# Prologue rework: entity and item projections packed into one full-height operand, entity row sum batched seven blocks per matmul, column scores split in two, and startup order changed

A Trainium2 kernel in raw Bass, reviewed for correctness before it was run.

## The reference

~~~python
import numpy as np
import jax
import jax.numpy as jnp
def _softmax(x, axis=-1):
    return jax.nn.softmax(x, axis=axis)
def _gelu(x):
    return jax.nn.gelu(x, approximate=True)
def _silu(x):
    return jax.nn.silu(x)
def _sigmoid(x):
    return jax.nn.sigmoid(x)
def _layernorm(x, axis=-1, eps=1e-05):
    m = jnp.mean(x, axis=axis, keepdims=True)
    v = jnp.var(x, axis=axis, keepdims=True)
    return (x - m) / jnp.sqrt(v + eps)
def _scatter_add(tgt, idx, src, axis=0):
    return tgt.at[idx].add(src)
def _segment_sum(src, seg, n):
    return jax.ops.segment_sum(src, seg, n)
kernel_name = 'mk_adj_resnorm_d1_adj_r2_fb9445'
def setup_inputs(seed: int=0):
    np.random.seed(seed)
    _w = jnp.asarray
    def _rec_inputs():
        import jax
        import jax.numpy as jnp
        _gk = jax.random.key(seed)
        x = -9.806e-05 + 1 * jax.random.normal(jax.random.fold_in(_gk, 1), (4096, 64), jnp.float32)
        _w = (1.0 + jnp.arange(4096, dtype=jnp.float32)) ** (-0.5)
        _w = _w / _w.mean()
        _pij = jnp.clip(0.000488281 * _w[:, None] * _w[None, :], 0.0, 1.0)
        _a = jax.random.uniform(jax.random.fold_in(_gk, 2), (4096, 4096)) < _pij
        adj = _a.astype(jnp.int32)
        return (x, adj)
    x, adj = _rec_inputs()
    def _L0_gnn_setup():
        import jax, jax.numpy as jnp
        import numpy as np
        ALPHA = 0.2
        NEG_BIG = -9000000000000000.0
        key = jax.random.key(seed)
        k1, k2, k3, k4, k5 = jax.random.split(key, 5)
        N, M, F_in, F_out = (4096, 4096, 64, 64)
        item_embs = jax.random.normal(k1, (N, F_in), dtype=jnp.float32)
        entity_embs = jax.random.normal(k2, (M, F_in), dtype=jnp.float32)
        adj = jax.random.randint(k3, (N, M), 0, 2, dtype=jnp.int32)
        W = jax.random.normal(k4, (F_in, F_out), dtype=jnp.float32)
        a = jax.random.normal(k5, (2 * F_out, 1), dtype=jnp.float32)
        return {'item_embs': item_embs, 'entity_embs': entity_embs, 'adj': adj, 'W': W, 'a': a}
    _L0_gnn_all = _L0_gnn_setup()
    _L0_gnn_in = {k: v for k, v in _L0_gnn_all.items() if k in ('entity_embs', 'W', 'a')}
    del _L0_gnn_all
    return {'x': x, 'adj': adj, 'L0_gnn_entity_embs': _L0_gnn_in['entity_embs'], 'L0_gnn_W': _L0_gnn_in['W'], 'L0_gnn_a': _L0_gnn_in['a']}
def reference(x, adj, L0_gnn_entity_embs, L0_gnn_W, L0_gnn_a):
    import jax
    import jax.numpy as jnp
    def _L0_gnn_ref(item_embs, entity_embs, adj, W, a):
        import jax, jax.numpy as jnp
        import numpy as np
        ALPHA = 0.2
        NEG_BIG = -9000000000000000.0
        F_out = W.shape[1]
        Wh = item_embs @ W
        We = entity_embs @ W
        a1 = a[:F_out, 0]
        a2 = a[F_out:, 0]
        scores = (Wh @ a1)[:, None] + (We @ a2)[None, :]
        e = jnp.where(scores > 0, scores, ALPHA * scores)
        e = jnp.where(adj > 0, e, NEG_BIG)
        attention = jax.nn.softmax(e, axis=1)
        entity_emb_weighted = attention @ entity_embs
        h_prime = entity_emb_weighted + item_embs
        return jax.nn.elu(h_prime)
    x = _layernorm(x + _L0_gnn_ref(x, L0_gnn_entity_embs, adj, L0_gnn_W, L0_gnn_a), axis=-1)
    return x
_drawn_inputs = setup_inputs
def setup_inputs(seed=0):
    import zlib
    import numpy as np
    out = dict(_drawn_inputs(seed))
    spreads = {}
    factors = {}
    for name, (base, spread) in spreads.items():
        noise = np.random.default_rng([zlib.crc32(name.encode()), seed]).standard_normal(out[name].shape)
        drawn = base * np.exp(spread * noise) if base else spread * noise
        out[name] = jnp.asarray(drawn.astype(out[name].dtype))
    for name, factor in factors.items():
        out[name] = (out[name] * factor).astype(out[name].dtype)
    return out
~~~

## The kernel before

This version passed the check below.

~~~python
import numpy as np
import concourse.bass as bass
from concourse import mybir
from contextlib import ExitStack
P = 128
N, M, F = 4096, 4096, 64
SIZES = (4, 8, 8, 8, 4)
T = max(SIZES)
NG = len(SIZES)
TILE0 = [sum(SIZES[:g]) for g in range(NG)]
NT = N // P
NB = M // P
H = M // 2
HB = NB // 2
HALVES = [(g, f, t) for g in range(NG) for f in range(2) for t in range(SIZES[g])]
RING = 28
AHEAD = 4
SLOTS = 4
PARTS = 6
LAG = 4
FA = F + 1
ALPHA = 0.2
BIG = 8192.0
EPS = 1e-5
def attention_layernorm(nc, x, adj, ent, xT, entT, wT, aT, out):
    fp32, bf16, i32 = mybir.dt.float32, mybir.dt.bfloat16, mybir.dt.int32
    ALU, ACT, AX = mybir.AluOpType, mybir.ActivationFunctionType, mybir.AxisListType
    def rows(a, g):
        part = a[P * TILE0[g]:P * (TILE0[g] + SIZES[g]), :]
        return part.rearrange("(p t) m -> p t m", p=P)
    ctx = ExitStack()
    with ctx:
        def sb(name, shape, dt):
            return ctx.enter_context(nc.sbuf_tensor(name, shape, dt))
        def sem(name):
            return ctx.enter_context(nc.semaphore(name))
        mask = sb("mask", [P, RING, H], bf16)
        qn = sb("qn", [P, M], bf16)
        found = sb("found", [P, H], bf16)
        pb = sb("pb", [P, N], fp32)
        ent_sb = sb("ent_sb", [P, NB, FA], fp32)
        x_sb = sb("x_sb", [P, T, F], fp32)
        leaky = sb("leaky", [P, SLOTS, P * T], fp32)
        wts = sb("wts", [P, SLOTS, P * T], fp32)
        diag = sb("diag", [P, 2, T, P], bf16)
        ident = sb("ident", [P, P], bf16)
        wT_sb = sb("wT_sb", [F, F], fp32)
        aT_sb = sb("aT_sb", [F, 2], fp32)
        a_rep = sb("a_rep", [F, 2, P], fp32)
        wa_rep = sb("wa_rep", [F, 2, P], fp32)
        wa2_row = sb("wa2_row", [P, F], fp32)
        onesf = sb("onesf", [P, P], fp32)
        identf = sb("identf", [P, P], fp32)
        acc_sb = sb("acc_sb", [FA, P * T], fp32)
        qcol = sb("qcol", [P, NB], fp32)
        q_hi = sb("q_hi", [P, NB], fp32)
        q_lo = sb("q_lo", [P, NB], fp32)
        pcol = sb("pcol", [P, NT], fp32)
        qm = sb("qm", [P, 2], fp32)
        qg = sb("qg", [P, 2], fp32)
        margin = sb("margin", [P, 1], fp32)
        qabs = sb("qabs", [P, 1], fp32)
        qrange = sb("qrange", [P, 1], fp32)
        qmin_neg = sb("qmin_neg", [P, 1], fp32)
        qmin = sb("qmin", [P, 1], fp32)
        qinv = sb("qinv", [P, 1], fp32)
        qoff = sb("qoff", [P, 1], fp32)
        top = sb("top", [P, 2, NT], fp32)
        empty = sb("empty", [P, NT], fp32)
        st = sb("st", [P, 4, T], fp32)
        ent_sum = sb("ent_sum", [P, FA], fp32)
        h = sb("h", [P, T, FA], fp32)
        e = sb("e", [P, T, F], fp32)
        y = sb("y", [P, T, F], fp32)
        rinv = sb("rinv", [P, T], fp32)
        mean = sb("mean", [P, T], fp32)
        var = sb("var", [P, T], fp32)
        rstd = sb("rstd", [P, T], fp32)
        mhalf = sb("mhalf", [P, T], fp32)
        y_out = sb("y_out", [P, T, F], fp32)
        ent_wa2 = wts[:, 0:2, :].rearrange("p s (b f) -> p (s b) f", f=F)
        turned = mask[0:F, RING - 8:RING, :].rearrange("p t m -> p (t m)").bitcast(fp32)
        xT_sb, entT_sb = turned[:, 0:N], turned[:, N:N + M]
        X = [ctx.enter_context(nc.psum_tensor(f"X{i}", [P, P * T], fp32)) for i in range(3)]
        acc = [ctx.enter_context(nc.psum_tensor(f"acc{i}", [P, 512], fp32)) for i in range(2)]
        bank = [X[i][:, 512 * k:512 * k + 512] for i in range(3) for k in range(2)] + [a[:, :] for a in acc]
        w_in = sem("w_in")
        xT_in = sem("xT_in")
        entT_in = sem("entT_in")
        ent_in = sem("ent_in")
        adj_in = [sem(f"adj_in{i}") for i in range(AHEAD)]
        x_in = sem("x_in")
        out_done = sem("out_done")
        ident_done = sem("ident_done")
        const_done = sem("const_done")
        wa_mm = sem("wa_mm")
        wa_done = sem("wa_done")
        rep_done = sem("rep_done")
        qcol_step = sem("qcol_step")
        qmax_done = sem("qmax_done")
        q_all = sem("q_all")
        q_step = sem("q_step")
        q_parts = sem("q_parts")
        scale_done = sem("scale_done")
        q_mm = sem("q_mm")
        p_mm = sem("p_mm")
        q_lo_rows = sem("q_lo_rows")
        q_hi_rows = sem("q_hi_rows")
        p_rows = sem("p_rows")
        pcol_mm = sem("pcol_mm")
        pcol_done = sem("pcol_done")
        sum_mm = sem("sum_mm")
        sum_done = sem("sum_done")
        top_done = sem("top_done")
        mask_done = sem("mask_done")
        st_step = sem("st_step")
        diag_done = sem("diag_done")
        x_done = sem("x_done")
        leaky_done = sem("leaky_done")
        z_done = sem("z_done")
        w_done = sem("w_done")
        w_used = sem("w_used")
        acc_free = sem("acc_free")
        sums_done = sem("sums_done")
        sums_free = sem("sums_free")
        ep_step = sem("ep_step")
        rinv_done = sem("rinv_done")
        att_done = sem("att_done")
        elu_step = sem("elu_step")
        elu_done = sem("elu_done")
        y_done = sem("y_done")
        block = ctx.enter_context(nc.Block())
        SUMS = LAG + 3
        passes = []
        for g in range(NG):
            passes += [(g, b) for b in range(SUMS)] + [(g - 1, None)] * (g > 0) + [(g, b) for b in range(SUMS, NB)]
        passes.append((NG - 1, None))
        place = {at: n for n, at in enumerate(passes)}
        def slot(g, b):
            return X[place[g, b] % len(X)]
        def searched(g, b):
            return 0 if g + 1 == NG else -(-(b + 1) * 2 * SIZES[g + 1] // NB)
        qneg = top[:, 0, 0:NB]
        def sums_at(t):
            return slice(512 * (t // 4) + FA * (t % 4), 512 * (t // 4) + FA * (t % 4) + FA)
        def cols(g):
            return P * SIZES[g]
        def blocks_before(n):
            g, f, _ = HALVES[n]
            return NB * g + HB * (f + 1)
        def halves_before(g):
            return 2 * TILE0[g]
        @block.sync
        def _(sp):
            sp.dma_start(wT_sb[:, :], wT).then_inc(w_in, 16)
            sp.dma_start(aT_sb[:, :], aT).then_inc(w_in, 16)
            sp.dma_start(entT_sb, entT).then_inc(entT_in, 16)
            sp.dma_start(xT_sb, xT).then_inc(xT_in, 16)
            sp.dma_start(x_sb[:, 0:SIZES[0], :], rows(x, 0)).then_inc(x_in, 16)
            for g in range(NG):
                sp.wait_ge(y_done, g + 1)
                sp.dma_start(rows(out, g), y_out[:, 0:SIZES[g], :]).then_inc(out_done, 16)
                if g + 1 < NG:
                    sp.dma_start(x_sb[:, 0:SIZES[g + 1], :], rows(x, g + 1)).then_inc(x_in, 16)
            sp.wait_ge(out_done, 16 * NG)
        @block.gpsimd
        def _(pool):
            pool.memset(ident[:, :], 0.0).then_inc(ident_done, 1)
            pool.memset(identf[:, :], 0.0).then_inc(ident_done, 1)
            pool.wait_ge(ident_done, 2)
            pool.affine_select(out=identf[:, :], in_=identf[:, :], compare_op=ALU.not_equal, fill=1.0,
                               base=0, pattern=[[-1, P]], channel_multiplier=1).then_inc(ident_done, 1)
            pool.affine_select(out=ident[:, :], in_=ident[:, :], compare_op=ALU.not_equal, fill=1.0,
                               base=0, pattern=[[-1, P]], channel_multiplier=1).then_inc(ident_done, 1)
            def load(n):
                g, f, t = HALVES[n]
                if n == RING - 8:
                    pool.wait_ge(pcol_mm, 1)
                if n >= RING and (n == RING or blocks_before(n - RING) != blocks_before(n - RING - 1)):
                    pool.wait_ge(x_done, blocks_before(n - RING))
                if n >= AHEAD:
                    pool.wait_ge(mask_done, n - AHEAD + 1)
                pool.dma_start(mask[:, n % RING, :], rows(adj, g)[:, t, H * f:H * f + H]).then_inc(adj_in[n % AHEAD], 16)
            chained = [0]
            def chain(ins):
                chained[0] += 1
                ins.then_inc(ep_step, 1)
                pool.wait_ge(ep_step, chained[0])
            def add_up(total, src, n):
                width = F // 2
                while width:
                    to = e[:, 0:n, 0:width] if width > 1 else total[:, 0:n].unsqueeze(2)
                    chain(pool.tensor_tensor(to, src[:, 0:n, 0:width], src[:, 0:n, width:2 * width], ALU.add))
                    src, width = e, width // 2
            def finish(g, part):
                n = SIZES[g]
                y_g, e_g, x_gr = y[:, 0:n, :], e[:, 0:n, :], x_sb[:, 0:n, :]
                small = lambda a: a[:, 0:n]
                spread = lambda a: a[:, 0:n].unsqueeze(2).to_broadcast([P, n, F])
                if part == 0:
                    pool.wait_ge(rinv_done, g + 1)
                    pool.wait_ge(x_in, 16 * (g + 1))
                    chain(pool.tensor_tensor(y_g, h[:, 0:n, 0:F], spread(rinv), ALU.mult))
                    pool.tensor_tensor(y_g, y_g, x_gr, ALU.add).then_inc(att_done, 1)
                elif part == 1:
                    pool.wait_ge(elu_done, g + 1)
                    chain(pool.tensor_tensor(y_g, y_g, e_g, ALU.add))
                    chain(pool.tensor_tensor(y_g, y_g, x_gr, ALU.add))
                elif part == 2:
                    add_up(mean, y, n)
                    chain(pool.tensor_scalar(small(mean), small(mean), 1.0 / F, 0.0, ALU.mult, ALU.add))
                elif part == 3:
                    chain(pool.tensor_tensor(y_g, y_g, spread(mean), ALU.subtract))
                    chain(pool.tensor_tensor(e_g, y_g, y_g, ALU.mult))
                elif part == 4:
                    add_up(var, e, n)
                    chain(pool.tensor_scalar(small(var), small(var), 1.0 / F, EPS, ALU.mult, ALU.add))
                    chain(pool.tensor_tensor(small(rstd), small(var), small(mhalf), ALU.pow))
                else:
                    if g >= 1:
                        pool.wait_ge(out_done, 16 * g)
                    pool.tensor_tensor(y_out[:, 0:n, :], y_g, spread(rstd), ALU.mult).then_inc(y_done, 1)
            for n in range(AHEAD):
                load(n)
            pool.wait_ge(qmax_done, 2)
            pool.partition_all_reduce(qg[:, :], qm[:, :], P, bass.bass_isa.ReduceOp.max).then_inc(q_all, 1)
            parts = []
            for g in range(NG):
                first = halves_before(g + 2) + searched(g + 1, SUMS) - 1 + AHEAD if g + 2 < NG else len(HALVES)
                parts += [(first + (part and part + 1), g, part) for part in range(PARTS)]
            for n in range(AHEAD, len(HALVES)):
                load(n)
                while parts[0][0] == n:
                    finish(*parts.pop(0)[1:])
            for _, g, part in parts:
                finish(g, part)
        @block.scalar
        def _(act):
            act.dma_start(ent_sb[:, :, 0:F], ent.rearrange("(b p) f -> p b f", p=P)).then_inc(ent_in, 16)
            act.wait_ge(scale_done, 1)
            for c in range(4, 8):
                act.wait_ge(q_mm, c + 1)
                act.activation(qn[:, 512 * c:512 * c + 512], bank[c], ACT.Identity, bias=qoff[:, :],
                               scale=qinv[:, :]).then_inc(q_hi_rows, 1)
            for c in range(8):
                act.wait_ge(p_mm, c + 1)
                act.activation(pb[:, 512 * c:512 * c + 512], bank[c], ACT.Copy).then_inc(p_rows, 1)
            act.wait_ge(p_rows, 8)
            act.wait_ge(q_parts, 1)
            def weights(g, b, c):
                part = wts[:, c, 0:cols(g)]
                act.wait_ge(z_done, NB * g + b + 1)
                act.activation(part, part, ACT.Exp, bias=q_lo[:, bass.ds(b, 1)]).then_inc(w_done, 1)
            def relus(g, b, c):
                act.activation(leaky[:, c, 0:cols(g)], pb[:, P * TILE0[g]:P * TILE0[g] + cols(g)], ACT.Relu,
                               bias=q_hi[:, bass.ds(b, 1)], scale=1 - ALPHA).then_inc(leaky_done, 1)
            def elu(g):
                y_g, e_g = y[:, 0:SIZES[g], :], e[:, 0:SIZES[g], :]
                act.wait_ge(att_done, g + 1)
                act.activation(e_g, y_g, ACT.Relu, scale=-1.0).then_inc(elu_step, 1)
                act.wait_ge(elu_step, 2 * g + 1)
                act.activation(e_g, e_g, ACT.Exp, scale=-1.0).then_inc(elu_step, 1)
                act.activation(y_g, y_g, ACT.Relu)
                act.wait_ge(elu_step, 2 * g + 2)
                act.activation(e_g, e_g, ACT.Copy, bias=-1.0).then_inc(elu_done, 1)
            def turns(g, first, last):
                with act.Fori(first, last) as v:
                    for c in range(SLOTS):
                        weights(g, SLOTS * v + c - SLOTS, c)
                        relus(g, SLOTS * v + c, c)
            for g in range(NG):
                for c in range(SLOTS):
                    if g:
                        weights(g - 1, NB - SLOTS + c, c)
                    relus(g, c, c)
                turns(g, 1, 3)
                if g:
                    elu(g - 1)
                turns(g, 3, NB // SLOTS)
            for c in range(SLOTS):
                weights(NG - 1, NB - SLOTS + c, c)
            elu(NG - 1)
        @block.vector
        def _(dve):
            dve.memset(onesf[:, :], 1.0).then_inc(const_done, 1)
            dve.memset(mhalf[:, :], -0.5)
            dve.memset(ent_sb[:, :, F:FA], 1.0).then_inc(const_done, 1)
            dve.wait_ge(const_done, 1)
            dve.wait_ge(w_in, 32)
            dve.tensor_tensor(a_rep[:, :, :], onesf[0:F, :].unsqueeze(1).to_broadcast([F, 2, P]),
                              aT_sb[:, :].unsqueeze(2).to_broadcast([F, 2, P]), ALU.mult).then_inc(rep_done, 1)
            dve.wait_ge(wa_mm, 1)
            dve.tensor_copy(wa_rep[:, :, :].rearrange("f k m -> f (k m)"), bank[0][0:F, 0:2 * P]).then_inc(wa_done, 1)
            dve.tensor_copy(wa2_row[:, :], bank[0][:, 2 * P:2 * P + F]).then_inc(wa_done, 1)
            dve.wait_ge(wa_done, 2)
            dve.wait_ge(ent_in, 16)
            dve.tensor_tensor(ent_wa2[:, :, :], ent_sb[:, :, 0:F], wa2_row[:, :].unsqueeze(1).to_broadcast([P, NB, F]),
                              ALU.mult).then_inc(qcol_step, 1)
            dve.wait_ge(qcol_step, 1)
            dve.tensor_reduce(qcol[:, :], ent_wa2[:, :, :], AX.X, ALU.add).then_inc(qcol_step, 1)
            dve.wait_ge(qcol_step, 2)
            dve.tensor_reduce(qm[:, 0:1], qcol[:, :], AX.X, ALU.max).then_inc(qmax_done, 1)
            dve.tensor_scalar(qneg, qcol[:, :], -1.0, None, ALU.mult).then_inc(q_step, 1)
            dve.wait_ge(q_step, 1)
            dve.tensor_reduce(qm[:, 1:2], qneg, AX.X, ALU.max).then_inc(qmax_done, 1)
            dve.tensor_scalar(q_hi[:, :], qcol[:, :], 1 - ALPHA, None, ALU.mult)
            dve.tensor_scalar(q_lo[:, :], qcol[:, :], ALPHA, None, ALU.mult).then_inc(q_parts, 1)
            dve.wait_ge(q_all, 1)
            dve.tensor_tensor(qabs[:, :], qg[:, 0:1], qg[:, 1:2], ALU.max)
            dve.tensor_tensor(qrange[:, :], qg[:, 0:1], qg[:, 1:2], ALU.add).then_inc(q_step, 1)
            dve.wait_ge(q_step, 2)
            dve.tensor_scalar(margin[:, :], qrange[:, :], 0.01, 1e-6, ALU.mult, ALU.add).then_inc(q_step, 1)
            dve.wait_ge(q_step, 3)
            dve.scalar_tensor_tensor(margin[:, :], qabs[:, :], 1e-4, margin[:, :], ALU.mult, ALU.add).then_inc(q_step, 1)
            dve.wait_ge(q_step, 4)
            dve.tensor_tensor(qmin_neg[:, :], qg[:, 1:2], margin[:, :], ALU.add)
            dve.scalar_tensor_tensor(qrange[:, :], margin[:, :], 2.0, qrange[:, :], ALU.mult, ALU.add).then_inc(q_step, 1)
            dve.wait_ge(q_step, 5)
            dve.reciprocal(qinv[:, :], qrange[:, :]).then_inc(q_step, 1)
            dve.tensor_scalar(qmin[:, :], qmin_neg[:, :], -1.0, None, ALU.mult)
            dve.wait_ge(q_step, 6)
            dve.tensor_tensor(qoff[:, :], qmin_neg[:, :], qinv[:, :], ALU.mult).then_inc(scale_done, 1)
            for i in range(2):
                dve.wait_ge(q_mm, 2 * i + 2)
                dve.tensor_scalar(qn[:, 1024 * i:1024 * i + 1024], X[i][:, :], qmin_neg[:, :], qinv[:, :], ALU.add,
                                  ALU.mult).then_inc(q_lo_rows, 1)
            dve.wait_ge(q_lo_rows, 2)
            def clamp(n):
                part = mask[:, n % RING, :]
                dve.wait_ge(adj_in[n % AHEAD], 16 * (n // AHEAD + 1))
                dve.tensor_scalar(part, part, 1.0, 0.0, ALU.min, ALU.max).then_inc(mask_done, 1)
            def search(n):
                if n + 1 < len(HALVES):
                    clamp(n + 1)
                g, f, t = HALVES[n]
                dve.wait_ge(mask_done, n + 1)
                if n:
                    dve.wait_ge(top_done, n)
                dve.tensor_tensor_reduce(out=found[:, :], in0=mask[:, n % RING, :], in1=qn[:, H * f:H * f + H],
                                         scale=1.0, scalar=0.0, op0=ALU.mult, op1=ALU.max,
                                         accum_out=top[:, f, TILE0[g] + t:TILE0[g] + t + 1]).then_inc(top_done, 1)
            def make_diag(g):
                m = SIZES[g]
                s = slice(TILE0[g], TILE0[g] + m)
                n = 6 * g
                dve.wait_ge(top_done, halves_before(g) + 2 * m)
                dve.tensor_tensor(st[:, 3, 0:m], top[:, 0, s], top[:, 1, s], ALU.max).then_inc(st_step, 1)
                dve.wait_ge(st_step, n + 1)
                dve.tensor_scalar(empty[:, s], st[:, 3, 0:m], 0.0, None, ALU.is_le)
                dve.tensor_scalar(st[:, 0, 0:m], st[:, 3, 0:m], qrange[:, :], qmin[:, :], ALU.mult, ALU.add).then_inc(st_step, 1)
                dve.wait_ge(st_step, n + 2)
                dve.tensor_tensor(st[:, 1, 0:m], st[:, 0, 0:m], pcol[:, s], ALU.add).then_inc(st_step, 1)
                dve.wait_ge(st_step, n + 3)
                dve.tensor_scalar(st[:, 2, 0:m], st[:, 1, 0:m], 0.0, 1 - ALPHA, ALU.max, ALU.mult).then_inc(st_step, 1)
                dve.wait_ge(st_step, n + 4)
                dve.scalar_tensor_tensor(st[:, 2, 0:m], st[:, 0, 0:m], ALPHA, st[:, 2, 0:m], ALU.mult, ALU.add).then_inc(st_step, 1)
                dve.wait_ge(st_step, n + 5)
                dve.tensor_scalar(st[:, 3, 0:m], st[:, 2, 0:m], -1.0, BIG, ALU.mult, ALU.add).then_inc(st_step, 1)
                dve.wait_ge(st_step, n + 6)
                dve.tensor_tensor(diag[:, g % 2, 0:m], ident[:, :].unsqueeze(1).to_broadcast([P, m, P]),
                                  st[:, 3, 0:m].unsqueeze(2).to_broadcast([P, m, P]), ALU.mult).then_inc(diag_done, 1)
            def exponents(g, b):
                i, n = NB * g + b, cols(g)
                if i >= SLOTS:
                    dve.wait_ge(w_used, i - SLOTS + 1)
                dve.wait_ge(x_done, i + 1)
                dve.wait_ge(leaky_done, i + 1)
                dve.scalar_tensor_tensor(wts[:, i % SLOTS, 0:n], slot(g, b)[:, 0:n], -BIG, leaky[:, i % SLOTS, 0:n],
                                         ALU.add, ALU.add).then_inc(z_done, 1)
            def take_acc(g):
                dve.wait_ge(w_used, NB * g + NB)
                if g:
                    dve.wait_ge(sums_done, g)
                for a in range(cols(g) // 512):
                    ins = dve.tensor_copy(acc_sb[:, 512 * a:512 * a + 512], acc[a][0:FA, :])
                ins.then_inc(acc_free, 1)
            def take_sums(g):
                dve.wait_ge(sums_done, g + 1)
                if g:
                    dve.wait_ge(y_done, g)
                for t in range(SIZES[g]):
                    r = TILE0[g] + t
                    ins = dve.scalar_tensor_tensor(h[:, t, :], ent_sum[:, :], empty[:, r:r + 1],
                                                   slot(g, None)[:, sums_at(t)], ALU.mult, ALU.add)
                ins.then_inc(sums_free, 1)
                dve.wait_ge(sums_free, g + 1)
                dve.reciprocal(rinv[:, 0:SIZES[g]], h[:, 0:SIZES[g], F]).then_inc(rinv_done, 1)
            def supertile(g):
                for b in range(NB):
                    for n in range(searched(g, b - 1), searched(g, b)):
                        search(halves_before(g + 1) + n)
                        if n == 2 * SIZES[g + 1] - 1:
                            make_diag(g + 1)
                    if g and b == LAG:
                        take_acc(g - 1)
                    if g and b == SUMS:
                        take_sums(g - 1)
                    exponents(g, b)
            clamp(0)
            for n in range(2 * SIZES[0]):
                if n == SIZES[0]:
                    dve.wait_ge(q_hi_rows, 4)
                search(n)
            dve.wait_ge(pcol_mm, 1)
            dve.tensor_copy(pcol[:, :], acc[0][:, 0:NT]).then_inc(pcol_done, 1)
            dve.wait_ge(sum_mm, 1)
            dve.tensor_copy(ent_sum[:, :], acc[1][:, 0:FA]).then_inc(sum_done, 1)
            dve.wait_ge(pcol_done, 1)
            dve.wait_ge(sum_done, 1)
            make_diag(0)
            for g in range(NG):
                supertile(g)
            take_acc(NG - 1)
            take_sums(NG - 1)
        @block.tensor
        def _(pe):
            pe.wait_ge(w_in, 32)
            pe.wait_ge(rep_done, 1)
            pe.matmul(bank[0][0:F, 0:2 * P], wT_sb[:, :], a_rep[:, :, :].rearrange("f k m -> f (k m)"), start=True, stop=True)
            pe.matmul(bank[0][:, 2 * P:2 * P + F], a_rep[:, 1, :], wT_sb[:, :], start=True, stop=True).then_inc(wa_mm, 1)
            pe.wait_ge(wa_done, 2)
            pe.wait_ge(entT_in, 16)
            for c in range(8):
                pe.matmul(bank[c], wa_rep[:, 1, :], entT_sb[:, 512 * c:512 * c + 512], start=True, stop=True).then_inc(q_mm, 1)
            pe.wait_ge(xT_in, 16)
            for c in range(8):
                if c < 4:
                    pe.wait_ge(q_lo_rows, c // 2 + 1)
                else:
                    pe.wait_ge(q_hi_rows, c - 3)
                pe.matmul(bank[c], wa_rep[:, 0, :], xT_sb[:, 512 * c:512 * c + 512], start=True, stop=True).then_inc(p_mm, 1)
            pe.wait_ge(p_rows, 7)
            for t in range(NT):
                ins = pe.matmul(acc[0][:, t:t + 1], xT_sb[:, P * t:P * t + P], wa_rep[:, 0, 0:1], start=True, stop=True)
            ins.then_inc(pcol_mm, 1)
            pe.wait_ge(p_rows, 8)
            pe.wait_ge(ent_in, 16)
            pe.wait_ge(const_done, 2)
            for b in range(NB):
                ins = pe.matmul(acc[1][:, 0:FA], onesf[:, :], ent_sb[:, b, :], start=(b == 0), stop=(b == NB - 1))
            ins.then_inc(sum_mm, 1)
            pe.wait_ge(pcol_done, 1)
            pe.wait_ge(ident_done, 4)
            def slot_free(g, b):
                n = place[g, b] - len(X)
                if n >= 0:
                    before, block = passes[n]
                    if block is None:
                        pe.wait_ge(sums_free, before + 1)
                    else:
                        pe.wait_ge(z_done, NB * before + block + 1)
            def turn(g, b):
                first = halves_before(g) + SIZES[g] * (b // HB)
                slot_free(g, b)
                for t in range(SIZES[g]):
                    ins = pe.matmul(slot(g, b)[:, P * t:P * t + P],
                                    mask[:, (first + t) % RING, P * (b % HB):P * (b % HB) + P],
                                    diag[:, g % 2, t, :], start=True, stop=True)
                ins.then_inc(x_done, 1)
            def weigh(g, b):
                i = NB * g + b
                pe.wait_ge(w_done, i + 1)
                if g and b == 0:
                    pe.wait_ge(acc_free, g)
                for a in range(cols(g) // 512):
                    ins = pe.matmul(acc[a][0:FA, :], ent_sb[:, b, :], wts[:, i % SLOTS, 512 * a:512 * a + 512],
                                    start=(b == 0), stop=(b == NB - 1))
                ins.then_inc(w_used, 1)
            def turn_back(g):
                pe.wait_ge(acc_free, g + 1)
                slot_free(g, None)
                for t in range(SIZES[g]):
                    ins = pe.transpose(slot(g, None)[:, sums_at(t)],
                                       acc_sb[:, P * t:P * t + P], identf[0:FA, 0:FA])
                ins.then_inc(sums_done, 1)
            for g in range(NG):
                pe.wait_ge(diag_done, g + 1)
                for b in range(NB):
                    turn(g, b)
                    if g and b == SUMS - 1:
                        turn_back(g - 1)
                    if b >= LAG:
                        weigh(g, b - LAG)
                    elif g:
                        weigh(g - 1, NB + b - LAG)
            for b in range(NB - LAG, NB):
                weigh(NG - 1, b)
            turn_back(NG - 1)
def kernel(x, adj, L0_gnn_entity_embs, L0_gnn_W, L0_gnn_a):
    import concourse.bacc as bacc
    from concourse.bass_utils import run_bass_kernel_spmd
    x, adj, ent = np.asarray(x), np.asarray(adj), np.asarray(L0_gnn_entity_embs)
    w, a = np.asarray(L0_gnn_W), np.asarray(L0_gnn_a)
    parts = [x[P * a:P * (a + n)].reshape(P, n, F).transpose(2, 1, 0).reshape(F, P * n) for a, n in zip(TILE0, SIZES)]
    xT = np.concatenate(parts, axis=1)
    arrays = {"x": x, "adj": adj, "ent": ent, "xT": xT, "entT": ent.T, "wT": w.T, "aT": a.reshape(2, F).T}
    arrays = {k: np.ascontiguousarray(v) for k, v in arrays.items()}
    nc = bacc.Bacc("TRN2", target_bir_lowering=False, num_devices=1)
    args = {k: nc.dram_tensor(f"{k}_dram", v.shape, mybir.dt.from_np(v.dtype), kind="ExternalInput").ap()
            for k, v in arrays.items()}
    out = nc.dram_tensor("out_dram", (N, F), mybir.dt.float32, kind="ExternalOutput").ap()
    attention_layernorm(nc, **args, out=out)
    r = run_bass_kernel_spmd(nc, [{f"{k}_dram": v for k, v in arrays.items()}], core_ids=[0])
    return r.results[0]["out_dram"]
~~~

## The change

The change shortens the kernel's prologue. `entT` and `xT` are stacked on partitions 0–63 and 64–127 of one buffer that takes four ring slots instead of eight, and a zero-padded `wa_rep` lets each full-height matmul select one half. The entity sum runs in five wide matmuls that a `tensor_reduce` folds. The first supertile's column scores are computed early, so that `make_diag(0)` can start before the remaining columns and the sum are done. Adjacency loads wait for the small inputs, the Exp table is warmed on ScalarE, and `clamp(0)` moves earlier.

~~~diff
--- before.py
+++ after.py
@@ -16,8 +16,9 @@
 RING = 28
 AHEAD = 4
 SLOTS = 4
 PARTS = 6
+SUM_BLOCKS = 7
 LAG = 4
 FA = F + 1
 ALPHA = 0.2
 BIG = 8192.0
@@ -43,12 +44,12 @@
         leaky = sb("leaky", [P, SLOTS, P * T], fp32)
         wts = sb("wts", [P, SLOTS, P * T], fp32)
         diag = sb("diag", [P, 2, T, P], bf16)
         ident = sb("ident", [P, P], bf16)
-        wT_sb = sb("wT_sb", [F, F], fp32)
+        wT_sb = sb("wT_sb", [F, 2, F], fp32)
         aT_sb = sb("aT_sb", [F, 2], fp32)
         a_rep = sb("a_rep", [F, 2, P], fp32)
-        wa_rep = sb("wa_rep", [F, 2, P], fp32)
+        wa_rep = sb("wa_rep", [P, 2, P], fp32)
         wa2_row = sb("wa2_row", [P, F], fp32)
         onesf = sb("onesf", [P, P], fp32)
         identf = sb("identf", [P, P], fp32)
         acc_sb = sb("acc_sb", [FA, P * T], fp32)
@@ -78,22 +79,21 @@
         rstd = sb("rstd", [P, T], fp32)
         mhalf = sb("mhalf", [P, T], fp32)
         y_out = sb("y_out", [P, T, F], fp32)
         ent_wa2 = wts[:, 0:2, :].rearrange("p s (b f) -> p (s b) f", f=F)
-        turned = mask[0:F, RING - 8:RING, :].rearrange("p t m -> p (t m)").bitcast(fp32)
-        xT_sb, entT_sb = turned[:, 0:N], turned[:, N:N + M]
+        turned = mask[:, RING - 4:RING, :].rearrange("p t m -> p (t m)").bitcast(fp32)
         X = [ctx.enter_context(nc.psum_tensor(f"X{i}", [P, P * T], fp32)) for i in range(3)]
         acc = [ctx.enter_context(nc.psum_tensor(f"acc{i}", [P, 512], fp32)) for i in range(2)]
         bank = [X[i][:, 512 * k:512 * k + 512] for i in range(3) for k in range(2)] + [a[:, :] for a in acc]
         w_in = sem("w_in")
-        xT_in = sem("xT_in")
-        entT_in = sem("entT_in")
+        turned_in = sem("turned_in")
         ent_in = sem("ent_in")
         adj_in = [sem(f"adj_in{i}") for i in range(AHEAD)]
         x_in = sem("x_in")
         out_done = sem("out_done")
         ident_done = sem("ident_done")
         const_done = sem("const_done")
+        wa_zero = sem("wa_zero")
         wa_mm = sem("wa_mm")
         wa_done = sem("wa_done")
         rep_done = sem("rep_done")
         qcol_step = sem("qcol_step")
@@ -151,12 +151,13 @@
         def halves_before(g):
             return 2 * TILE0[g]
         @block.sync
         def _(sp):
-            sp.dma_start(wT_sb[:, :], wT).then_inc(w_in, 16)
+            sp.dma_start(wT_sb[:, 0, :], wT).then_inc(w_in, 16)
+            sp.dma_start(wT_sb[:, 1, :], wT).then_inc(w_in, 16)
             sp.dma_start(aT_sb[:, :], aT).then_inc(w_in, 16)
-            sp.dma_start(entT_sb, entT).then_inc(entT_in, 16)
-            sp.dma_start(xT_sb, xT).then_inc(xT_in, 16)
+            sp.dma_start(turned[0:F], entT).then_inc(turned_in, 16)
+            sp.dma_start(turned[F:2 * F], xT).then_inc(turned_in, 16)
             sp.dma_start(x_sb[:, 0:SIZES[0], :], rows(x, 0)).then_inc(x_in, 16)
             for g in range(NG):
                 sp.wait_ge(y_done, g + 1)
                 sp.dma_start(rows(out, g), y_out[:, 0:SIZES[g], :]).then_inc(out_done, 16)
@@ -173,10 +174,10 @@
             pool.affine_select(out=ident[:, :], in_=ident[:, :], compare_op=ALU.not_equal, fill=1.0,
                                base=0, pattern=[[-1, P]], channel_multiplier=1).then_inc(ident_done, 1)
             def load(n):
                 g, f, t = HALVES[n]
-                if n == RING - 8:
-                    pool.wait_ge(pcol_mm, 1)
+                if n == RING - 4:
+                    pool.wait_ge(pcol_mm, 2)
                 if n >= RING and (n == RING or blocks_before(n - RING) != blocks_before(n - RING - 1)):
                     pool.wait_ge(x_done, blocks_before(n - RING))
                 if n >= AHEAD:
                     pool.wait_ge(mask_done, n - AHEAD + 1)
@@ -219,8 +220,10 @@
                 else:
                     if g >= 1:
                         pool.wait_ge(out_done, 16 * g)
                     pool.tensor_tensor(y_out[:, 0:n, :], y_g, spread(rstd), ALU.mult).then_inc(y_done, 1)
+            pool.wait_ge(w_in, 48)
+            pool.wait_ge(ent_in, 16)
             for n in range(AHEAD):
                 load(n)
             pool.wait_ge(qmax_done, 2)
             pool.partition_all_reduce(qg[:, :], qm[:, :], P, bass.bass_isa.ReduceOp.max).then_inc(q_all, 1)
@@ -236,8 +239,10 @@
                 finish(g, part)
         @block.scalar
         def _(act):
             act.dma_start(ent_sb[:, :, 0:F], ent.rearrange("(b p) f -> p b f", p=P)).then_inc(ent_in, 16)
+            act.wait_ge(const_done, 2)
+            act.activation(rstd[:, :], mhalf[:, :], ACT.Exp)
             act.wait_ge(scale_done, 1)
             for c in range(4, 8):
                 act.wait_ge(q_mm, c + 1)
                 act.activation(qn[:, 512 * c:512 * c + 512], bank[c], ACT.Identity, bias=qoff[:, :],
@@ -281,19 +286,26 @@
                 weights(NG - 1, NB - SLOTS + c, c)
             elu(NG - 1)
         @block.vector
         def _(dve):
+            def clamp(n):
+                part = mask[:, n % RING, :]
+                dve.wait_ge(adj_in[n % AHEAD], 16 * (n // AHEAD + 1))
+                dve.tensor_scalar(part, part, 1.0, 0.0, ALU.min, ALU.max).then_inc(mask_done, 1)
             dve.memset(onesf[:, :], 1.0).then_inc(const_done, 1)
-            dve.memset(mhalf[:, :], -0.5)
+            dve.memset(mhalf[:, :], -0.5).then_inc(const_done, 1)
+            dve.memset(wa_rep[:, :, :], 0.0).then_inc(wa_zero, 1)
             dve.memset(ent_sb[:, :, F:FA], 1.0).then_inc(const_done, 1)
             dve.wait_ge(const_done, 1)
-            dve.wait_ge(w_in, 32)
+            dve.wait_ge(w_in, 48)
             dve.tensor_tensor(a_rep[:, :, :], onesf[0:F, :].unsqueeze(1).to_broadcast([F, 2, P]),
                               aT_sb[:, :].unsqueeze(2).to_broadcast([F, 2, P]), ALU.mult).then_inc(rep_done, 1)
             dve.wait_ge(wa_mm, 1)
-            dve.tensor_copy(wa_rep[:, :, :].rearrange("f k m -> f (k m)"), bank[0][0:F, 0:2 * P]).then_inc(wa_done, 1)
+            dve.wait_ge(wa_zero, 1)
+            dve.tensor_copy(wa_rep[0:F, 0, :], bank[0][0:F, P:2 * P]).then_inc(wa_done, 1)
+            dve.tensor_copy(wa_rep[F:2 * F, 1, :], bank[0][F:2 * F, 0:P]).then_inc(wa_done, 1)
             dve.tensor_copy(wa2_row[:, :], bank[0][:, 2 * P:2 * P + F]).then_inc(wa_done, 1)
-            dve.wait_ge(wa_done, 2)
+            dve.wait_ge(wa_done, 3)
             dve.wait_ge(ent_in, 16)
             dve.tensor_tensor(ent_wa2[:, :, :], ent_sb[:, :, 0:F], wa2_row[:, :].unsqueeze(1).to_broadcast([P, NB, F]),
                               ALU.mult).then_inc(qcol_step, 1)
             dve.wait_ge(qcol_step, 1)
@@ -319,17 +331,14 @@
             dve.reciprocal(qinv[:, :], qrange[:, :]).then_inc(q_step, 1)
             dve.tensor_scalar(qmin[:, :], qmin_neg[:, :], -1.0, None, ALU.mult)
             dve.wait_ge(q_step, 6)
             dve.tensor_tensor(qoff[:, :], qmin_neg[:, :], qinv[:, :], ALU.mult).then_inc(scale_done, 1)
+            clamp(0)
             for i in range(2):
                 dve.wait_ge(q_mm, 2 * i + 2)
                 dve.tensor_scalar(qn[:, 1024 * i:1024 * i + 1024], X[i][:, :], qmin_neg[:, :], qinv[:, :], ALU.add,
                                   ALU.mult).then_inc(q_lo_rows, 1)
             dve.wait_ge(q_lo_rows, 2)
-            def clamp(n):
-                part = mask[:, n % RING, :]
-                dve.wait_ge(adj_in[n % AHEAD], 16 * (n // AHEAD + 1))
-                dve.tensor_scalar(part, part, 1.0, 0.0, ALU.min, ALU.max).then_inc(mask_done, 1)
             def search(n):
                 if n + 1 < len(HALVES):
                     clamp(n + 1)
                 g, f, t = HALVES[n]
@@ -395,51 +404,56 @@
                         take_acc(g - 1)
                     if g and b == SUMS:
                         take_sums(g - 1)
                     exponents(g, b)
-            clamp(0)
             for n in range(2 * SIZES[0]):
                 if n == SIZES[0]:
                     dve.wait_ge(q_hi_rows, 4)
                 search(n)
             dve.wait_ge(pcol_mm, 1)
-            dve.tensor_copy(pcol[:, :], acc[0][:, 0:NT]).then_inc(pcol_done, 1)
+            dve.tensor_copy(pcol[:, 0:SIZES[0]], acc[0][:, 512 - NT:512 - NT + SIZES[0]]).then_inc(pcol_done, 1)
+            dve.wait_ge(pcol_done, 1)
+            make_diag(0)
+            dve.wait_ge(pcol_mm, 2)
+            dve.tensor_copy(pcol[:, SIZES[0]:NT], acc[1][:, 512 - NT + SIZES[0]:512]).then_inc(pcol_done, 1)
             dve.wait_ge(sum_mm, 1)
-            dve.tensor_copy(ent_sum[:, :], acc[1][:, 0:FA]).then_inc(sum_done, 1)
-            dve.wait_ge(pcol_done, 1)
-            dve.wait_ge(sum_done, 1)
-            make_diag(0)
+            dve.tensor_reduce(ent_sum[:, :], acc[1][:, 0:FA * SUM_BLOCKS].rearrange("p (b f) -> p f b", f=FA),
+                              AX.X, ALU.add).then_inc(sum_done, 1)
             for g in range(NG):
                 supertile(g)
             take_acc(NG - 1)
             take_sums(NG - 1)
         @block.tensor
         def _(pe):
-            pe.wait_ge(w_in, 32)
+            pe.wait_ge(w_in, 48)
             pe.wait_ge(rep_done, 1)
-            pe.matmul(bank[0][0:F, 0:2 * P], wT_sb[:, :], a_rep[:, :, :].rearrange("f k m -> f (k m)"), start=True, stop=True)
-            pe.matmul(bank[0][:, 2 * P:2 * P + F], a_rep[:, 1, :], wT_sb[:, :], start=True, stop=True).then_inc(wa_mm, 1)
-            pe.wait_ge(wa_done, 2)
-            pe.wait_ge(entT_in, 16)
+            pe.matmul(bank[0][:, 0:2 * P], wT_sb[:, :, :].rearrange("g k f -> g (k f)"), a_rep[:, :, :].rearrange("f k m -> f (k m)"), start=True, stop=True)
+            pe.matmul(bank[0][:, 2 * P:2 * P + F], a_rep[:, 1, :], wT_sb[:, 0, :], start=True, stop=True).then_inc(wa_mm, 1)
+            pe.wait_ge(wa_done, 3)
+            pe.wait_ge(turned_in, 32)
             for c in range(8):
-                pe.matmul(bank[c], wa_rep[:, 1, :], entT_sb[:, 512 * c:512 * c + 512], start=True, stop=True).then_inc(q_mm, 1)
-            pe.wait_ge(xT_in, 16)
+                pe.matmul(bank[c], wa_rep[:, 0, :], turned[:, 512 * c:512 * c + 512], start=True, stop=True).then_inc(q_mm, 1)
             for c in range(8):
                 if c < 4:
                     pe.wait_ge(q_lo_rows, c // 2 + 1)
                 else:
                     pe.wait_ge(q_hi_rows, c - 3)
-                pe.matmul(bank[c], wa_rep[:, 0, :], xT_sb[:, 512 * c:512 * c + 512], start=True, stop=True).then_inc(p_mm, 1)
+                pe.matmul(bank[c], wa_rep[:, 1, :], turned[:, 512 * c:512 * c + 512], start=True, stop=True).then_inc(p_mm, 1)
+            def p_cols(a, first, last):
+                for t in range(first, last):
+                    ins = pe.matmul(acc[a][:, 512 - NT + t:512 - NT + t + 1], turned[:, P * t:P * t + P], wa_rep[:, 1, 0:1], start=True, stop=True)
+                ins.then_inc(pcol_mm, 1)
             pe.wait_ge(p_rows, 7)
-            for t in range(NT):
-                ins = pe.matmul(acc[0][:, t:t + 1], xT_sb[:, P * t:P * t + P], wa_rep[:, 0, 0:1], start=True, stop=True)
-            ins.then_inc(pcol_mm, 1)
+            p_cols(0, 0, SIZES[0])
             pe.wait_ge(p_rows, 8)
             pe.wait_ge(ent_in, 16)
-            pe.wait_ge(const_done, 2)
-            for b in range(NB):
-                ins = pe.matmul(acc[1][:, 0:FA], onesf[:, :], ent_sb[:, b, :], start=(b == 0), stop=(b == NB - 1))
+            pe.wait_ge(const_done, 3)
+            for b in range(0, NB, SUM_BLOCKS):
+                k = min(SUM_BLOCKS, NB - b)
+                ins = pe.matmul(acc[1][:, 0:FA * k], onesf[:, :], ent_sb[:, b:b + k, :].rearrange("p b f -> p (b f)"),
+                                start=(b == 0), stop=(b + k >= NB))
             ins.then_inc(sum_mm, 1)
+            p_cols(1, SIZES[0], NT)
             pe.wait_ge(pcol_done, 1)
             pe.wait_ge(ident_done, 4)
             def slot_free(g, b):
                 n = place[g, b] - len(X)
~~~

## The check

The check is the build for the chip, then a run in the instruction-level simulator with its race detector on. The run must end, and the outputs must be finite and agree with the reference within bounds. The ways it can end:

A. it passes
B. a data race: two accesses to the same memory (SBUF, PSUM or DRAM) that nothing orders, a PSUM bank conflict among them
C. a semaphore race: a wait that different increments can meet, or an increment or clear that is not ordered with a wait and can change what the wait sees
D. deadlock or hang: instructions wait on each other for ever, whether the build finds the cycle, the simulator stops, or the run times out
E. NaN or inf turns up in an output or on the way
F. wrong values: finite, but they differ from the reference by more than the check allows
G. a read of memory that was never written or still holds another tile's data, or an access out of bounds
H. the build refuses the kernel: no space, an operand or instruction that the hardware rules do not allow, or a check of the builder such as low-precision accumulation
I. the chip stops the program with an error

## The review, before the run

**Packed operand and its ring slots.** `turned` is `mask[:, RING - 4:RING, :]`, which is 4 × 2048 bf16 = 4096 fp32 per partition. That is exactly one row of `entT` or `xT`.
- Both DMAs add 16 to `turned_in`. PE waits for the total, 32, so no partial count can pass the wait.
- The first load into slots 24–27 is n = 24, guarded by `pool.wait_ge(pcol_mm, 2)`. The second `pcol_mm` increment sits on the last matmul that reads `turned`.
- No cycle arises. Before `pcol_mm` reaches 2, VectorE needs only loads 0–8, and load 24 is far behind those.

**`wa_rep`.** The memset covers all 128 partitions and VectorE waits `wa_zero` before the partial copies.
- The first matmul has a stationary operand of 64 × 128 (two copies of `wT`), so wa appears on rows 0–63 and again on 64–127.
- Rows 0–63 of plane 0 take `bank[0][0:F, P:2 * P]` (a2, entities). Rows 64–127 of plane 1 take `bank[0][F:2 * F, 0:P]` (a1, items).
- The q matmuls use plane 0; the p matmuls and `p_cols` use plane 1. The other half multiplies zero by loaded finite data, so the result is unchanged.
- There are three copies, and both waits on `wa_done` ask for 3.

**Counts.**
- `w_in` has three DMAs, and every wait is 48.
- `const_done` is raised three times, all by VectorE in order: `onesf`, `mhalf`, the ones column. The waits are 1 (VectorE), 2 (ScalarE) and 3 (PE), each matching what it reads.
- `pcol_done` reaches 2; PE needs only the first, which frees `acc[0]`.

**`acc[0]`.** Four columns, 480–483, are written after `p_rows` 7, when ScalarE has drained bank 6. VectorE copies them after `pcol_mm` 1. The next PE write, `weigh(0, 0)`, follows `pcol_done` 1.

**`acc[1]`, the place that deserves the least trust.**
- The sums use columns 0–454 (65 × 7). The late column scores use 484–511, so nothing overlaps.
- The blocks are 7, 7, 7, 7, 4. Only b = 0 has `start`, and it sets the bits over all 455 columns; the last matmul accumulates into the first 260.
- `p_cols(1, …)` then issues `start=True` in the same bank. The Trainium skill's page on PSUM says this clears bits, not data, and the sums are already complete. The earlier version already read columns after later starts in the same bank.
- Columns 260–454 are never covered by a matmul with `stop`. A strict element-wise group check could object, but written-bit semantics do not.
- VectorE waits `pcol_mm` 2 and `sum_mm` 1 before reducing, so PE has left the bank. Supertile 0 has 512 columns and uses only `acc[0]`. The next PE write to `acc[1]` is in supertile 1, behind `acc_free`.

**Removed same-engine waits.** `make_diag(1)` reads `pcol[:, 4:12]` with no wait on `pcol_done` 2, but it waits `top_done` 24, raised by later VectorE instructions. `ent_sum` is read in `take_sums(0)`, after `sums_done`, which descends from `acc_free`, raised by VectorE after the reduction. The code already relies on this for `empty` and `qmin`.

**Table warm-up.** ScalarE writes `rstd` with no increment. Pool's later write follows `elu_done`, raised by a later ScalarE instruction, so the two writes are ordered.

**Startup order.** Pool's new waits on `w_in` and `ent_in` depend only on SP and ScalarE DMAs. `clamp(0)` needs load 0, issued before the wait for `qmax_done`. No loop.

**Shapes and space.**
- The reduction view is `[128, 65, 7]` into `[128, 65]`; moving width is 455 ≤ 512.
- Partition starts are 0 and 64.
- SBUF grows by 256 bytes per partition, to about 204 KiB of the 208 KiB usable.

**Numerics.** Only the order of the fp32 entity sum changes, and that sum matters only for rows without neighbours.

Chances: A 0.82, B 0.04, C 0.01, D 0.02, E 0.01, F 0.03, G 0.02, H 0.04, I 0.01.

Forecast: A

## The result

The version passed the check.

## An earlier try

An earlier version of this change produced NaN or inf:

~~~text
NonfiniteError: dt.float32@wts_set:[[4096, 128], [1, 512]]_acted has 3 nonfinite elements, 0.00457763671875%
~~~

From that version to this one:

~~~diff
--- before.py
+++ after.py
@@ -17,6 +17,7 @@
 AHEAD = 4
 SLOTS = 4
 PARTS = 6
+SUM_BLOCKS = 7
 LAG = 4
 FA = F + 1
 ALPHA = 0.2
@@ -44,10 +45,10 @@
         wts = sb("wts", [P, SLOTS, P * T], fp32)
         diag = sb("diag", [P, 2, T, P], bf16)
         ident = sb("ident", [P, P], bf16)
-        wT_sb = sb("wT_sb", [F, F], fp32)
+        wT_sb = sb("wT_sb", [F, 2, F], fp32)
         aT_sb = sb("aT_sb", [F, 2], fp32)
         a_rep = sb("a_rep", [F, 2, P], fp32)
-        wa_rep = sb("wa_rep", [F, 2, P], fp32)
+        wa_rep = sb("wa_rep", [P, 2, P], fp32)
         wa2_row = sb("wa2_row", [P, F], fp32)
         onesf = sb("onesf", [P, P], fp32)
         identf = sb("identf", [P, P], fp32)
@@ -79,20 +80,19 @@
         mhalf = sb("mhalf", [P, T], fp32)
         y_out = sb("y_out", [P, T, F], fp32)
         ent_wa2 = wts[:, 0:2, :].rearrange("p s (b f) -> p (s b) f", f=F)
-        turned = mask[0:F, RING - 8:RING, :].rearrange("p t m -> p (t m)").bitcast(fp32)
-        xT_sb, entT_sb = turned[:, 0:N], turned[:, N:N + M]
+        turned = mask[:, RING - 4:RING, :].rearrange("p t m -> p (t m)").bitcast(fp32)
         X = [ctx.enter_context(nc.psum_tensor(f"X{i}", [P, P * T], fp32)) for i in range(3)]
         acc = [ctx.enter_context(nc.psum_tensor(f"acc{i}", [P, 512], fp32)) for i in range(2)]
         bank = [X[i][:, 512 * k:512 * k + 512] for i in range(3) for k in range(2)] + [a[:, :] for a in acc]
         w_in = sem("w_in")
-        xT_in = sem("xT_in")
-        entT_in = sem("entT_in")
+        turned_in = sem("turned_in")
         ent_in = sem("ent_in")
         adj_in = [sem(f"adj_in{i}") for i in range(AHEAD)]
         x_in = sem("x_in")
         out_done = sem("out_done")
         ident_done = sem("ident_done")
         const_done = sem("const_done")
+        wa_zero = sem("wa_zero")
         wa_mm = sem("wa_mm")
         wa_done = sem("wa_done")
         rep_done = sem("rep_done")
@@ -152,10 +152,11 @@
             return 2 * TILE0[g]
         @block.sync
         def _(sp):
-            sp.dma_start(wT_sb[:, :], wT).then_inc(w_in, 16)
+            sp.dma_start(wT_sb[:, 0, :], wT).then_inc(w_in, 16)
+            sp.dma_start(wT_sb[:, 1, :], wT).then_inc(w_in, 16)
             sp.dma_start(aT_sb[:, :], aT).then_inc(w_in, 16)
-            sp.dma_start(entT_sb, entT).then_inc(entT_in, 16)
-            sp.dma_start(xT_sb, xT).then_inc(xT_in, 16)
+            sp.dma_start(turned[0:F], entT).then_inc(turned_in, 16)
+            sp.dma_start(turned[F:2 * F], xT).then_inc(turned_in, 16)
             sp.dma_start(x_sb[:, 0:SIZES[0], :], rows(x, 0)).then_inc(x_in, 16)
             for g in range(NG):
                 sp.wait_ge(y_done, g + 1)
@@ -174,8 +175,8 @@
                                base=0, pattern=[[-1, P]], channel_multiplier=1).then_inc(ident_done, 1)
             def load(n):
                 g, f, t = HALVES[n]
-                if n == RING - 8:
-                    pool.wait_ge(pcol_mm, 1)
+                if n == RING - 4:
+                    pool.wait_ge(pcol_mm, 2)
                 if n >= RING and (n == RING or blocks_before(n - RING) != blocks_before(n - RING - 1)):
                     pool.wait_ge(x_done, blocks_before(n - RING))
                 if n >= AHEAD:
@@ -220,6 +221,8 @@
                     if g >= 1:
                         pool.wait_ge(out_done, 16 * g)
                     pool.tensor_tensor(y_out[:, 0:n, :], y_g, spread(rstd), ALU.mult).then_inc(y_done, 1)
+            pool.wait_ge(w_in, 48)
+            pool.wait_ge(ent_in, 16)
             for n in range(AHEAD):
                 load(n)
             pool.wait_ge(qmax_done, 2)
@@ -237,6 +240,8 @@
         @block.scalar
         def _(act):
             act.dma_start(ent_sb[:, :, 0:F], ent.rearrange("(b p) f -> p b f", p=P)).then_inc(ent_in, 16)
+            act.wait_ge(const_done, 2)
+            act.activation(rstd[:, :], mhalf[:, :], ACT.Exp)
             act.wait_ge(scale_done, 1)
             for c in range(4, 8):
                 act.wait_ge(q_mm, c + 1)
@@ -282,17 +287,24 @@
             elu(NG - 1)
         @block.vector
         def _(dve):
+            def clamp(n):
+                part = mask[:, n % RING, :]
+                dve.wait_ge(adj_in[n % AHEAD], 16 * (n // AHEAD + 1))
+                dve.tensor_scalar(part, part, 1.0, 0.0, ALU.min, ALU.max).then_inc(mask_done, 1)
             dve.memset(onesf[:, :], 1.0).then_inc(const_done, 1)
-            dve.memset(mhalf[:, :], -0.5)
+            dve.memset(mhalf[:, :], -0.5).then_inc(const_done, 1)
+            dve.memset(wa_rep[:, :, :], 0.0).then_inc(wa_zero, 1)
             dve.memset(ent_sb[:, :, F:FA], 1.0).then_inc(const_done, 1)
             dve.wait_ge(const_done, 1)
-            dve.wait_ge(w_in, 32)
+            dve.wait_ge(w_in, 48)
             dve.tensor_tensor(a_rep[:, :, :], onesf[0:F, :].unsqueeze(1).to_broadcast([F, 2, P]),
                               aT_sb[:, :].unsqueeze(2).to_broadcast([F, 2, P]), ALU.mult).then_inc(rep_done, 1)
             dve.wait_ge(wa_mm, 1)
-            dve.tensor_copy(wa_rep[:, :, :].rearrange("f k m -> f (k m)"), bank[0][0:F, 0:2 * P]).then_inc(wa_done, 1)
+            dve.wait_ge(wa_zero, 1)
+            dve.tensor_copy(wa_rep[0:F, 0, :], bank[0][0:F, P:2 * P]).then_inc(wa_done, 1)
+            dve.tensor_copy(wa_rep[F:2 * F, 1, :], bank[0][F:2 * F, 0:P]).then_inc(wa_done, 1)
             dve.tensor_copy(wa2_row[:, :], bank[0][:, 2 * P:2 * P + F]).then_inc(wa_done, 1)
-            dve.wait_ge(wa_done, 2)
+            dve.wait_ge(wa_done, 3)
             dve.wait_ge(ent_in, 16)
             dve.tensor_tensor(ent_wa2[:, :, :], ent_sb[:, :, 0:F], wa2_row[:, :].unsqueeze(1).to_broadcast([P, NB, F]),
                               ALU.mult).then_inc(qcol_step, 1)
@@ -320,15 +332,12 @@
             dve.tensor_scalar(qmin[:, :], qmin_neg[:, :], -1.0, None, ALU.mult)
             dve.wait_ge(q_step, 6)
             dve.tensor_tensor(qoff[:, :], qmin_neg[:, :], qinv[:, :], ALU.mult).then_inc(scale_done, 1)
+            clamp(0)
             for i in range(2):
                 dve.wait_ge(q_mm, 2 * i + 2)
                 dve.tensor_scalar(qn[:, 1024 * i:1024 * i + 1024], X[i][:, :], qmin_neg[:, :], qinv[:, :], ALU.add,
                                   ALU.mult).then_inc(q_lo_rows, 1)
             dve.wait_ge(q_lo_rows, 2)
-            def clamp(n):
-                part = mask[:, n % RING, :]
-                dve.wait_ge(adj_in[n % AHEAD], 16 * (n // AHEAD + 1))
-                dve.tensor_scalar(part, part, 1.0, 0.0, ALU.min, ALU.max).then_inc(mask_done, 1)
             def search(n):
                 if n + 1 < len(HALVES):
                     clamp(n + 1)
@@ -396,49 +405,54 @@
                     if g and b == SUMS:
                         take_sums(g - 1)
                     exponents(g, b)
-            clamp(0)
             for n in range(2 * SIZES[0]):
                 if n == SIZES[0]:
                     dve.wait_ge(q_hi_rows, 4)
                 search(n)
             dve.wait_ge(pcol_mm, 1)
-            dve.tensor_copy(pcol[:, :], acc[0][:, 0:NT]).then_inc(pcol_done, 1)
+            dve.tensor_copy(pcol[:, 0:SIZES[0]], acc[0][:, 512 - NT:512 - NT + SIZES[0]]).then_inc(pcol_done, 1)
+            dve.wait_ge(pcol_done, 1)
+            make_diag(0)
+            dve.wait_ge(pcol_mm, 2)
+            dve.tensor_copy(pcol[:, SIZES[0]:NT], acc[1][:, 512 - NT + SIZES[0]:512]).then_inc(pcol_done, 1)
             dve.wait_ge(sum_mm, 1)
-            dve.tensor_copy(ent_sum[:, :], acc[1][:, 0:FA]).then_inc(sum_done, 1)
-            dve.wait_ge(pcol_done, 1)
-            dve.wait_ge(sum_done, 1)
-            make_diag(0)
+            dve.tensor_reduce(ent_sum[:, :], acc[1][:, 0:FA * SUM_BLOCKS].rearrange("p (b f) -> p f b", f=FA),
+                              AX.X, ALU.add).then_inc(sum_done, 1)
             for g in range(NG):
                 supertile(g)
             take_acc(NG - 1)
             take_sums(NG - 1)
         @block.tensor
         def _(pe):
-            pe.wait_ge(w_in, 32)
+            pe.wait_ge(w_in, 48)
             pe.wait_ge(rep_done, 1)
-            pe.matmul(bank[0][0:F, 0:2 * P], wT_sb[:, :], a_rep[:, :, :].rearrange("f k m -> f (k m)"), start=True, stop=True)
-            pe.matmul(bank[0][:, 2 * P:2 * P + F], a_rep[:, 1, :], wT_sb[:, :], start=True, stop=True).then_inc(wa_mm, 1)
-            pe.wait_ge(wa_done, 2)
-            pe.wait_ge(entT_in, 16)
+            pe.matmul(bank[0][:, 0:2 * P], wT_sb[:, :, :].rearrange("g k f -> g (k f)"), a_rep[:, :, :].rearrange("f k m -> f (k m)"), start=True, stop=True)
+            pe.matmul(bank[0][:, 2 * P:2 * P + F], a_rep[:, 1, :], wT_sb[:, 0, :], start=True, stop=True).then_inc(wa_mm, 1)
+            pe.wait_ge(wa_done, 3)
+            pe.wait_ge(turned_in, 32)
             for c in range(8):
-                pe.matmul(bank[c], wa_rep[:, 1, :], entT_sb[:, 512 * c:512 * c + 512], start=True, stop=True).then_inc(q_mm, 1)
-            pe.wait_ge(xT_in, 16)
+                pe.matmul(bank[c], wa_rep[:, 0, :], turned[:, 512 * c:512 * c + 512], start=True, stop=True).then_inc(q_mm, 1)
             for c in range(8):
                 if c < 4:
                     pe.wait_ge(q_lo_rows, c // 2 + 1)
                 else:
                     pe.wait_ge(q_hi_rows, c - 3)
-                pe.matmul(bank[c][0:64], wa_rep[:, 0, 0:64], xT_sb[:, 512 * c:512 * c + 512], start=True, stop=True).then_inc(p_mm, 1)
+                pe.matmul(bank[c], wa_rep[:, 1, :], turned[:, 512 * c:512 * c + 512], start=True, stop=True).then_inc(p_mm, 1)
+            def p_cols(a, first, last):
+                for t in range(first, last):
+                    ins = pe.matmul(acc[a][:, 512 - NT + t:512 - NT + t + 1], turned[:, P * t:P * t + P], wa_rep[:, 1, 0:1], start=True, stop=True)
+                ins.then_inc(pcol_mm, 1)
             pe.wait_ge(p_rows, 7)
-            for t in range(NT):
-                ins = pe.matmul(acc[0][:, t:t + 1], xT_sb[:, P * t:P * t + P], wa_rep[:, 0, 0:1], start=True, stop=True)
-            ins.then_inc(pcol_mm, 1)
+            p_cols(0, 0, SIZES[0])
             pe.wait_ge(p_rows, 8)
             pe.wait_ge(ent_in, 16)
-            pe.wait_ge(const_done, 2)
-            for b in range(NB):
-                ins = pe.matmul(acc[1][0:FA, 0:FA], onesf[:, 0:FA], ent_sb[:, b, :], start=(b == 0), stop=(b == NB - 1))
+            pe.wait_ge(const_done, 3)
+            for b in range(0, NB, SUM_BLOCKS):
+                k = min(SUM_BLOCKS, NB - b)
+                ins = pe.matmul(acc[1][:, 0:FA * k], onesf[:, :], ent_sb[:, b:b + k, :].rearrange("p b f -> p (b f)"),
+                                start=(b == 0), stop=(b + k >= NB))
             ins.then_inc(sum_mm, 1)
+            p_cols(1, SIZES[0], NT)
             pe.wait_ge(pcol_done, 1)
             pe.wait_ge(ident_done, 4)
             def slot_free(g, b):
~~~

## Why

**Height of the score rows.** An earlier try shows what was at stake. It issued `pe.matmul(bank[c][0:64], wa_rep[:, 0, 0:64], ...)`, while ScalarE still copied `bank[c]` on all 128 partitions into `pb`.
- Rows 64–127 of each bank still held the entity scores from the `q_mm` matmuls. They had been written and were finite, so the copy itself met nothing unwritten.
- `pb` feeds the Relu that fills `leaky`, but the row bound in `diag` comes from `pcol`, which was correct. The bound and the exponent then used different scores, so a masked-in pair could exceed the range of Exp.
- The report is 3 nonfinite elements in a `[[4096, 128], [1, 512]]` result of `wts`. That is 3 of 65,536, a supertile of four tiles. It does not say which partitions.
- The version before the change wrote all 128 rows and passed. The try's other narrowing, `acc[1][0:FA, 0:FA]`, reaches `ent_sum` and, through `h`, the epilogue, but not `wts`.

The present version writes the whole of `bank[c]` from `wa_rep[:, 1, :]`, so every row of `pb` holds the item score.

**Packed contraction.** Each score matmul now contracts over 128 rows, of which 64 must count for nothing.
- `dve.memset(wa_rep[:, :, :], 0.0)` clears both planes. `dve.wait_ge(wa_zero, 1)` orders the copies after it, and `wa_done` 3 orders PE after the copies.
- Without the memset, half of each plane would never have been written. With the planes exchanged, item and entity scores would swap. Neither was run.
- `pe.wait_ge(turned_in, 32)` is the full count of the two DMAs, so both halves are loaded and the zeros multiply finite data.

**Ring slots.** `turned` occupies slots 24–27. Load 24 waits `pcol_mm` 2, raised by the last matmul that reads the buffer. It also waits `mask_done` 21, and VectorE issues clamp 20 only after its own `dve.wait_ge(pcol_mm, 2)`, so the order holds twice.

**Shared bank `acc[1]`.** The batched sum uses columns 0–454 and the late scores use 484–511.
- The first sum matmul, with `start`, covers all 455 columns. The last has four blocks and accumulates into 260 of them.
- The late scores come afterwards, each with `start=True`. By the Trainium skill's PSUM page, such a start clears written-bits over the bank and leaves the data, so finished sums survive.
- Placing `p_cols(1, …)` between two sum matmuls would have made the next sum matmul overwrite its partial result. That was not run.
- VectorE reads after `pcol_mm` 2 and `sum_mm` 1. PE next writes this bank in supertile 1, behind `acc_free`.

**Columns read without their own wait.** `make_diag(0)` needs only `pcol[:, 0:4]`, which `pcol_done` 1 covers. `make_diag(1)` reads columns 4–11 and waits `top_done` 24, raised by VectorE searches after the second copy. `ent_sum` is read behind `sums_done`, which depends on an `acc_free` raised after the reduction.

**What is not settled.** No run isolates the packed operand, the batched sum, the split scores or the new startup order. The pass covers them together. No timing is shown, so whether the prologue is shorter is open.

## On a chip

The simulator pass does not show the accuracy of the chip's fp32 matmuls on the zero-padded operand, nor any gain in time; nothing shown measures either. That finished sums in `acc[1]` survive the later `start=True` matmuls on trn2 rests on the Trainium skill's page on PSUM, which reports that only bits are cleared.

## The review in hindsight

The forecast was right. The deciding step was the work on `acc[1]`: columns 0–454 against 484–511, the late scores issued only after the sums are complete, and a start that clears bits but not data. The pass also closes the doubt the review left there about columns 260–454 having no matmul with `stop`.

There is one real gap. The review says "the p matmuls and `p_cols` use plane 1" and checks the contraction rows and the planes, but never sets the output height of the p matmuls against their reader. `act.activation(pb[:, 512 * c:512 * c + 512], bank[c], ACT.Copy)` reads all 128 partitions of a bank that the q matmuls filled just before. A shorter output would leave finite stale scores, which is what the earlier try did. The changed line writes the whole of `bank[c]`, so the conclusion stands, but the check belonged in the review.

## What to carry to other kernels

When a matmul's output is narrowed, or its operand repacked, compare the partitions it writes with the partitions every reader takes: rows left over from an earlier use of the bank may be finite, and may show up only later, as an overflow in an exponential. When two halves share one full-height operand, check that the unused rows of the weights are zeroed before the partial copies and that the wait covers both loads. When two results share a PSUM bank, check that their columns are disjoint and that no `start` falls between the matmuls of an unfinished sum.
